# A change to a kernel

A Trainium2 kernel in raw Bass. Each change is traced through the code before it is run; then its result is given, and at the end why.

## The inputs

From the reference program:

~~~python
kernel_name = 'mk_adaln_d1_jaxref_r8_92bda3'
~~~

The reference program's inputs, by name, type and shape:

~~~text
L0_attn_x: float32 [4, 1024, 128]
L0_attn_Wq: float32 [128, 128]
L0_attn_Wk: float32 [128, 128]
L0_attn_Wv: float32 [128, 128]
L0_attn_Wo: float32 [128, 128]
L0_ffn_rw1: float32 [128, 128]
L0_ffn_rb1: float32 [128]
L0_ffn_rw2: float32 [128, 8]
L0_ffn_rb2: float32 [8]
L0_ffn_we1: float32 [8, 128, 512]
L0_ffn_be1: float32 [8, 512]
L0_ffn_we2: float32 [8, 512, 128]
L0_ffn_be2: float32 [8, 128]
L0_c: float32 [4, 128]
L0_wmod: float32 [128, 768]
~~~

## The kernel

This version passes the check below. Parts that the changes do not touch are left out, as marked.

~~~python
from contextlib import ExitStack
import concourse.bass as bass
import concourse.mybir as mybir
import numpy as np
F32 = mybir.dt.float32
BF16 = mybir.dt.bfloat16
I32 = mybir.dt.int32
ALU = mybir.AluOpType
ACT = mybir.ActivationFunctionType
AX = mybir.AxisListType
P = 128
B, S, D = 4, 1024, 128
HEADS, HD = 16, 8
NE, HID = 8, 512
NT = S // P
GH = 4
GROUPS = HEADS // GH
NG = B * GROUPS
GF = GH * HD
EPS = 1e-5
BANK = 512
TERMS = ((0, 0), (0, 1), (1, 0), (1, 1), (0, 2), (2, 0))
TERM_ROWS = len(TERMS) * HD
SCORE_ROWS = TERM_ROWS + 3
ROW_TILE = P // 2
STEPS = 16
ALL_STEPS = NG * STEPS
LEAD = 16
UNITS = GH * NT
ALL_UNITS = NG * UNITS
CHUNKS = 2 * NG
RING = 3
BANKS_S = 3
SETS = 3
ROUTE_BANKS = 2
HC = HID // P
EARLY = B - 1
ROOM = (EARLY * S // P, S // P)
TILES = (EARLY * 2 * S // P + NE - 1, 2 * S // P + NE - 1)
FIRST_ROOM = (0, NE * ROOM[0] + 1)
SLOT_TILES = FIRST_ROOM[1] + NE * ROOM[1] + 1
# ... lines 42 to 48 stand in the diff
W_UP, W_B1, W_B2, W_END = 0, HID, HID + HC, HID + HC + D
assert CLEARS * CLEAR == SLOT_TILES
PAD = 4
ROUTE = ("ctx0", "ctx1", "proj0", "proj1", "turn0", "turn1", "router0", "router1", "logits0", "logits1", "counts")
class Count:
    def __init__(self):
        self.seen = 0
    def at(self, n):
        self.seen = max(self.seen, n)
        return n
    def more(self, n=1):
        return self.at(self.seen + n)
    def back(self, n=None):
        n = self.seen if n is None else n
        self.seen -= n
        return -n
def build(nc, t):
    with ExitStack() as ctx:
        def sb(name, shape, dt=F32):
            return ctx.enter_context(nc.sbuf_tensor(name, shape, dt))
        def scratch(name, shape, dt):
            return nc.dram_tensor(name, shape, dt, kind="Internal").ap()
        k = {
# ... lines 72 to 78 stand in the diff
            "ident16": sb("ident16", [P, P], BF16),
            "rsqrt_exp": sb("rsqrt_exp", [P, NT]),
            "wo": sb("wo", [P, D]), "rw1": sb("rw1", [P, D]), "rw2": sb("rw2", [P, NE]),
            "rb1": sb("rb1", [P, 1]), "rb2": sb("rb2", [P, NE]),
            "before": sb("before", [P, P]),
            "v": sb("v", [P, NG, NT, GF]),
            "ctx": sb("ctx", [P, 2, NT, D]),
            "w_all": sb("w_all", [P, NE, W_END]),
            "w_down": sb("w_down", [P, NE, HC, D]),
            "weights_in": ctx.enter_context(nc.semaphore("weights_in")),
        }
        k["routing"] = routing(nc, ctx, k)
        with ExitStack() as operands:
            for name in ("q_set", "k_set"):
                k[name] = [operands.enter_context(nc.sbuf_tensor(f"{name}{i}", [P, 2, S], BF16)) for i in range(SETS)]
            k["v_grp"] = [operands.enter_context(nc.sbuf_tensor(f"v_grp{i}", [P, NT, GH, 32], F32))
                          for i in range(2)]
            k["set_in"] = [operands.enter_context(nc.semaphore(f"set_in{i}")) for i in range(SETS)]
            k["zero_rows"] = operands.enter_context(nc.sbuf_tensor("zero_rows", [P, CLEAR * SLOT_W], F32))
            k["slots_cleared"] = operands.enter_context(nc.semaphore("slots_cleared"))
            k["parts"] = [operands.enter_context(nc.sbuf_tensor(f"parts{i}", [P, 3, S], BF16)) for i in range(2)]
            for name in ("parts_ready", "parts_stored"):
                k[name] = operands.enter_context(nc.semaphore(name))
            prepare(nc, t, k)
            attend(nc, t, k)
        mix(nc, t, k)
LOADS = 4
def load_set(sp, k, group):
    i = group % SETS
    for dst, src in ((k["q_set"][i], k["q_terms"]), (k["k_set"][i], k["k_terms"])):
        for r in range(2):
            row = ROW_TILE * r
            sp.dma_start(dst[row:row + TERM_ROWS, :, :],
                         src[:, group, r].rearrange("t f u n -> t f (u n)")).then_inc(k["set_in"][i], 16)
def store_parts(sp, k, b):
    for qk, name in enumerate(("q_terms", "k_terms")):
        terms = k[name].rearrange("t (b g) r f u n -> t b (g r f u) n", b=B)
        sp.wait_ge(k["parts_ready"], qk + 1)
        for n, term in enumerate(TERMS):
            sp.dma_start(terms[n, b], k["parts"][qk][:, term[qk], :]).then_inc(k["parts_stored"], 16)
    sp.sem_inc(k["parts_ready"], -2)
def prepare(nc, t, k):
    with ExitStack() as ctx:
        def sb(name, shape, dt=F32):
            return ctx.enter_context(nc.sbuf_tensor(name, shape, dt))
        def sem(name):
            return ctx.enter_context(nc.semaphore(name))
        c_t = sb("c_t", [P, B])
        silu_c = sb("silu_c", [P, B])
        silu_cb = sb("silu_cb", [P, B, P])
        wmod = sb("wmod", [P, 6 * D])
        wq, wk, wv = sb("wq", [P, D]), sb("wk", [P, D]), sb("wv", [P, D])
        rope = sb("rope", [P, S])
        g_sign = sb("g_sign", [P, B * 2, D])
        g_size = sb("g_size", [P, B * 2, D])
        stats = sb("stats", [P, NT, 6])
        mean_var = sb("mean_var", [P, NT, 2])
        var_eps = sb("var_eps", [P, NT])
        scale = sb("scale", [P, NT])
        xn = sb("xn", [P, NT, D])
        xm = sb("xm", [P, NT, D])
        h = sb("h", [P, NT, D])
        h_t = sb("h_t1", [P, S])
        rot = [sb(f"rot{i}", [P, S]) for i in range(2)]
        rest = [sb(f"rest{i}", [P, S]) for i in range(2)]
# ... lines 144 to 156 left out
        pool_done = sem("prep_pool_done")
# ... lines 158 to 165 left out
        qk_ps_ready = sem("qk_ps_ready")
        v_ps_ready = sem("v_ps_ready")
        rot_ready = sem("rot_ready")
        part0_ready = sem("part0_ready")
        rest_ready = sem("rest_ready")
        part1_ready = sem("part1_ready")
        parts_ready = k["parts_ready"]
        block = ctx.enter_context(nc.Block())
        loads = [(c_t, t["c_t"]), (wmod, t["wmod"]), (wq, t["wq_t"]), (wk, t["wk_t"]), (wv, t["wv_t"]),
                 (rope, t["rope"])]
        later_loads = [(k["wo"], t["wo_t"]), (k["rw1"], t["rw1"]), (k["rw2"], t["rw2"]), (k["rb1"], t["rb1"]),
                       (k["rb2"], t["rb2"].to_broadcast([P, NE])), (k["before"], t["before"])]
        @block.sync
        def _(sp):
            for dst, src in loads:
                sp.dma_start(dst[:], src).then_inc(consts_in, 16)
            sp.dma_start(k["x"][:], t["x"].rearrange("b (t p) d -> p b t d", p=P)).then_inc(x_in, 16)
            for dst, src in later_loads:
                sp.dma_start(dst[:], src).then_inc(later_consts_in, 16)
            with sp.Fori(0, 2) as b:
                store_parts(sp, k, b)
            load_set(sp, k, 0)
            with sp.Fori(2, B - 1) as b:
                store_parts(sp, k, b)
            sp.wait_ge(later_consts_in, 16 * len(later_loads))
        @block.gpsimd
        def _(pool):
            own = Count()
            pool.memset(k["rsqrt_exp"][:], -0.5).then_inc(pool_done, 1)
            pool.memset(k["ident"][:], 0.0).then_inc(pool_done, 1)
            pool.memset(k["ident16"][:], 0.0).then_inc(pool_done, 1)
            pool.wait_ge(pool_done, own.more(3))
            for m in ("ident", "ident16"):
                pool.affine_select(out=k[m][:], in_=k[m][:], compare_op=ALU.not_equal, fill=1.0, base=0,
                                   pattern=[[-1, P]], channel_multiplier=1).then_inc(ident_ready, 1)
            pool.sem_inc(pool_done, own.back())
            var, normed = Count(), Count()
            def norm_scale():
                pool.wait_ge(var_ready, var.more())
                pool.tensor_tensor(scale[:], var_eps[:], k["rsqrt_exp"][:], ALU.pow).then_inc(scale_ready, 1)
                pool.sem_inc(var_ready, var.back())
            pool.sem_inc(h_used, 1)
            def modulate(b):
                shape = [P, NT // 2, D]
                for half in range(2):
                    tiles = slice(half * NT // 2, (half + 1) * NT // 2)
                    pool.wait_ge(xn_ready, normed.more())
                    pool.tensor_tensor(xm[:, tiles], xn[:, tiles], k["mod"][:, b, 1, :].unsqueeze(1).to_broadcast(shape),
                                       ALU.mult).then_inc(pool_done, 1)
                    pool.wait_ge(pool_done, own.more())
                    if half == 0:
                        pool.wait_ge(h_used, 1)
                        pool.sem_inc(h_used, -1)
                    else:
                        pool.sem_inc(xn_used, 1)
                    pool.tensor_tensor(h[:, tiles], xm[:, tiles], k["mod"][:, b, 0, :].unsqueeze(1).to_broadcast(shape),
                                       ALU.add).then_inc(h_ready, 1)
                pool.sem_inc(xn_ready, normed.back(2))
                pool.sem_inc(pool_done, own.back(2))
            for i in range(2):
# ... lines 226 to 232 stand in the diff
                norm_scale()
            modulate(B - 1)
        @block.scalar
        def _(act):
            act.wait_ge(consts_in, 16 * len(loads))
            act.activation(silu_c[:], c_t[:], ACT.Silu).then_inc(silu_c_ready, 1)
            h_t_ps, v_ps = Count(), Count()
            rotated, rests, stored = Count(), Count(), Count()
            act.sem_inc(parts_stored, 16 * 2 * len(TERMS))
            with act.Fori(0, B) as b:
                for c in range(2):
                    act.wait_ge(h_t_ps_ready, h_t_ps.more())
                    act.copy(h_t[:, c * BANK:(c + 1) * BANK],
                             ps_t[:, c * BANK:(c + 1) * BANK]).then_inc(h_t_ready, 1)
                act.wait_ge(parts_stored, stored.more(16 * 2 * len(TERMS)))
                for qk in range(2):
                    act.wait_ge(rot_ready, rotated.more())
                    act.copy(parts[qk][:, 0, :], rot[qk][:]).then_inc(part0_ready, 1)
                for qk in range(2):
                    act.wait_ge(rest_ready, rests.more())
                    act.copy(parts[qk][:, 1, :], rest[qk][:]).then_inc(part1_ready, 1)
                act.wait_ge(v_ps_ready, v_ps.more())
                v_of = k["v"].rearrange("p (b g) t f -> p b g t f", b=B)
                act.copy(v_of[:, b], ps_v[:].rearrange("p (t g f) -> p g t f", t=NT, g=GROUPS))
                act.sem_inc(h_t_ps_ready, h_t_ps.back(2))
                act.sem_inc(parts_stored, stored.back(16 * 2 * len(TERMS)))
                act.sem_inc(rot_ready, rotated.back(2))
                act.sem_inc(rest_ready, rests.back(2))
                act.sem_inc(v_ps_ready, v_ps.back(1))
        @block.vector
        def _(dve):
            own, scaled = Count(), Count()
            def link(ins):
                ins.then_inc(dve_done, 1)
                dve.wait_ge(dve_done, own.more())
            def norm_variance(b):
                for i in range(NT):
                    dve.bn_stats(stats[:, i, :], k["x"][:, b, i, :]).then_inc(dve_done, 1)
                dve.wait_ge(dve_done, own.more(NT))
                for i in range(NT):
                    dve.bn_aggr(mean_var[:, i, :], stats[:, i, :]).then_inc(dve_done, 1)
                dve.wait_ge(dve_done, own.more(NT))
                dve.tensor_scalar(var_eps[:], mean_var[:, :, 1], EPS, None, ALU.add).then_inc(var_ready, 1)
            def norm_rows(b):
                dve.wait_ge(scale_ready, scaled.more())
                dve.wait_ge(xn_used, 1)
                dve.sem_inc(xn_used, -1)
                for i in range(NT):
                    ins = dve.tensor_scalar(xn[:, i, :], k["x"][:, b, i, :], mean_var[:, i, 0:1],
                                            scale[:, i:i + 1], ALU.subtract, ALU.mult)
                    if i % 4 == 3:
                        ins.then_inc(xn_ready, 1)
                dve.sem_inc(dve_done, own.back())
                dve.sem_inc(scale_ready, scaled.back())
            dve.sem_inc(xn_used, 1)
            dve.wait_ge(x_in, 16)
            norm_variance(0)
            dve.wait_ge(silu_c_ready, 1)
            dve.tensor_copy(silu_cb[:], silu_c[:].unsqueeze(2).to_broadcast([P, B, P])).then_inc(silu_cb_ready, 1)
            norm_rows(0)
            mod = k["mod"][:].rearrange("p b s d -> p (b s d)")
            for b in range(B):
# ... lines 295 to 299 left out
            dve.wait_ge(dve_done, own.more(2 * B))
# ... lines 301 to 305 left out
            link(dve.tensor_scalar(one_c, one_c, 1.0, None, ALU.add))
            dve.scalar_tensor_tensor(out=gate, in0=g_sign[:], scalar=-1.0, in1=g_size[:], op0=ALU.add,
                                     op1=ALU.mult).then_inc(mod_ready, 1)
            dve.sem_inc(dve_done, own.back())
# ... lines 310 to 312 left out
            def split(b, norm_next):
# ... lines 314 to 316 left out
                for qk in range(2):
                    dve.wait_ge(qk_ps_ready, qk_ps.more())
                    dve.tensor_tensor(rot[qk][:], ps[1 + qk][:], rope[:], ALU.mult).then_inc(rot_ready, 1)
                for qk in range(2):
                    dve.wait_ge(part0_ready, part0.more())
                    dve.tensor_tensor(rest[qk][:], rot[qk][:], parts[qk][:, 0, :],
                                      ALU.subtract).then_inc(rest_ready, 1)
                for qk in range(2):
                    dve.wait_ge(part1_ready, part1.more())
                    dve.tensor_tensor(parts[qk][:, 2, :], rest[qk][:], parts[qk][:, 1, :],
                                      ALU.subtract).then_inc(parts_ready, 1)
                dve.sem_inc(qk_ps_ready, qk_ps.back())
                dve.sem_inc(part0_ready, part0.back())
                dve.sem_inc(part1_ready, part1.back())
# ... lines 331 to 336 left out
            with dve.Fori(0, B - 1) as b:
                split(b, True)
            split(B - 1, False)
        @block.tensor
        def _(pe):
            pe.wait_ge(silu_cb_ready, 1)
            pe.wait_ge(consts_in, 16 * len(loads))
            for b in range(B):
# ... lines 345 to 351 left out
            with pe.Fori(0, B):
                for i in range(NT):
                    if i % 4 == 0:
                        pe.wait_ge(h_ready, h_in.more())
# ... lines 356 to 358 left out
                pe.wait_ge(h_t_ready, h_t_in.more(2))
# ... lines 360 to 370 left out
                pe.sem_inc(h_ready, h_in.back(2))
                pe.sem_inc(h_t_ready, h_t_in.back(2))
# ... lines 373 to 392 left out
    order = [("negated", 0)] + [(0, place) for place in range(GH)] + [(1, 0)]
# ... lines 394 to 408 left out
def attend(nc, t, k):
    with ExitStack() as ctx:
        def sb(name, shape, dt=F32):
            return ctx.enter_context(nc.sbuf_tensor(name, shape, dt))
        def psum(name, shape, dt=F32):
            return ctx.enter_context(nc.psum_tensor(name, shape, dt))
        def sem(name):
            return ctx.enter_context(nc.semaphore(name))
# ... lines 417 to 443 left out
        spare = [part[:].rearrange("p a s -> p (a s)").bitcast(F32)[:, 0:S] for part in k["parts"]]
# ... lines 445 to 447 left out
        def _(sp):
# ... lines 449 to 456 left out
            def clear_slots(first, n):
                for i in range(first, min(first + n, CLEARS)):
                    sp.dma_start(clear[i], k["zero_rows"][:]).then_inc(k["slots_cleared"], 16)
# ... lines 460 to 470 left out
            store_parts(sp, k, B - 1)
# ... lines 472 to 483 left out
        def _(pool):
# ... lines 485 to 497 left out
            def split_max(g):
# ... lines 499 to 501 left out
                pool.wait_ge(max_step, max_steps.more())
                pool.tensor_tensor(max_rest[:], top[:], out[:, :, 0, :], ALU.subtract).then_inc(max_step, 1)
                pool.wait_ge(max_step, max_steps.more())
                pool.tensor_copy(out[:, :, 1, :], max_rest[:]).then_inc(max_step, 1)
                pool.wait_ge(max_step, max_steps.more())
# ... lines 507 to 558 left out
        def _(pe):
# ... lines 560 to 636 left out
            def route_slot(what, b):
                if what == "ctx0":
                    pe.wait_ge(r.ctx_ready, CHUNKS // B * (b + 1))
# ... lines 640 to 660 left out
        def _(act):
            def exp(s, place):
# ... lines 663 to 666 left out
                act.activation(probs[:, s % RING, place, :], ps_scores[n % BANKS_S][:], ACT.Exp,
                               scale=float(HD) ** -0.5).then_inc(slot_taken, 1)
# ... lines 669 to 721 left out
        def _(dve):
            def take_max(n):
                g, u, tile, c = n // UNITS, n // 2 % 2, n % UNITS // 4, n % 2
                dve.wait_ge(max_scores_ready, n + 1)
                dve.reduce_max(half_max[g % 2][:, c, 2 * u:2 * u + 2, tile],
                               ps_max[n % 2][:].rearrange("p (r n) -> p r n", r=2), axis=AX.X).then_inc(max_taken, 1)
# ... lines 728 to 778 left out
def routing(nc, ctx, k):
    def sb(name, shape, dt=F32):
        return ctx.enter_context(nc.sbuf_tensor(name, shape, dt))
    def sem(name):
        return ctx.enter_context(nc.semaphore(name))
    r = Routing()
    r.wo, r.rw1, r.rw2, r.rb1, r.rb2, r.before = (k[name] for name in ("wo", "rw1", "rw2", "rb1", "rb2", "before"))
    r.h = sb("h2", [P, NT, SLOT_W])
# ... lines 787 to 789 left out
    r.order = sb("order", [P, NE])
    r.lower = sb("lower", [P, NE, NE])
    r.tile_no = sb("tile_no", [P, max(TILES), NE])
    r.token = sb("token", [P, NT])
# ... lines 794 to 798 left out
    r.run = [sb(f"run{i}", [P, PAD + NT, NE]) for i in range(3)]
# ... lines 800 to 806 left out
    r.weight = sb("weight", [P, B, 2, NT])
    r.tiles_i, r.tiles_s, r.tiles_f = sb("tiles_i", [P, NE], I32), sb("tiles_s", [P, NE], I32), sb("tiles_f", [P, NE])
# ... lines 809 to 813 left out
    r.slot = sb("slot", [P, B, 2, NT], I32)
# ... lines 815 to 817 left out
    r.expert = sb("expert", [P, ALL_TILES], I32)
    r.tile_at = sb("tile_at", [P, ALL_TILES], I32)
# ... lines 820 to 835 left out
    r.destined = sem("destined")
    r.scattered = sem("scattered")
    return r
def route_buffers(r, sb, suffix, ctx_t=None, attn=None):
    r.ctx_t = sb(f"route_ctx_t{suffix}", [P, S]) if ctx_t is None else ctx_t
# ... lines 841 to 843 left out
    r.h_t, r.router_act = sb(f"route_h_t{suffix}", [P, S]), sb(f"router_act{suffix}", [P, S])
# ... lines 845 to 848 left out
def route_rows(eng, k, r, step, steps, parts):
    def mod(b, i, at):
        return k["mod"][:, b, i, :].unsqueeze(1).to_broadcast([P, at.stop - at.start, D])
    def by_parts(op):
# ... lines 853 to 855 left out
        eng.wait_ge(step, steps.more(parts))
    def gate(b):
        by_parts(lambda at: eng.tensor_tensor(r.gated[:, at], r.attn[:, at], mod(b, 2, at), ALU.mult))
    def residual(b):
        by_parts(lambda at: eng.tensor_tensor(k["x"][:, b, at], k["x"][:, b, at], r.gated[:, at], ALU.add))
        eng.sem_inc(r.x1_ready, 1)
    def norm(b, half):
        if half == 0:
            eng.wait_ge(r.scale_ready, b + 1)
        for i in range(half * NT // 2, (half + 1) * NT // 2):
            eng.tensor_scalar(r.xn[:, i, :], k["x"][:, b, i, :], r.mean_var[:, i, 0:1], r.scale[:, i:i + 1],
                              ALU.subtract, ALU.mult).then_inc(step, 1)
        eng.wait_ge(step, steps.more(NT // 2))
    def modulate(b):
        by_parts(lambda at: eng.tensor_tensor(r.xn[:, at], r.xn[:, at], mod(b, 4, at), ALU.mult))
    def shift(b):
        if b:
            eng.wait_ge(r.scattered, scattered_by(b - 1, 1))
        by_parts(lambda at: eng.tensor_tensor(r.h[:, at, 0:D], r.xn[:, at], mod(b, 3, at), ALU.add))
        eng.sem_inc(r.h_ready, 1)
    def update(b):
        by_parts(lambda at: eng.tensor_tensor(r.gated[:, at], r.h[:, at, 0:D], mod(b, 5, at), ALU.mult))
        by_parts(lambda at: eng.tensor_tensor(k["x"][:, b, at], k["x"][:, b, at], r.gated[:, at], ALU.add))
        eng.sem_inc(r.x2_ready, 1)
    rows = Steps()
    rows.gate = gate
    rows.residual = residual
    rows.norm = norm
    rows.modulate = modulate
    rows.shift = shift
    rows.update = update
    return rows
def route_on_pool(pool, k, r):
    def tables():
        pool.memset(r.ones[:], 1.0).then_inc(r.tables_ready, 1)
        pool.memset(r.both[:], 0.0).then_inc(r.tables_ready, 1)
        pool.memset(r.lower[:], 0.0).then_inc(r.tables_ready, 1)
        pool.memset(r.order[:], 0.0).then_inc(r.tables_ready, 1)
        pool.iota(r.token[:], [[P, NT]], base=0, channel_multiplier=1,
                  allow_small_or_imprecise_dtypes=True).then_inc(r.tables_ready, 1)
        pool.memset(r.h[:, :, D:], 0.0).then_inc(r.tables_ready, 1)
        for run in r.run:
            pool.memset(run[:], 0.0).then_inc(r.tables_ready, 1)
        pool.tensor_scalar(r.rb1_half[:], r.rb1[:], 0.5, None, ALU.mult).then_inc(r.tables_ready, 1)
        pool.wait_ge(r.tables_ready, 10)
        for e in range(NE):
            pool.memset(r.order[:, e:e + 1], float(NE - e)).then_inc(r.tables_ready, 1)
            pool.memset(r.lower[:, e, 0:max(e, 1)], float(e > 0)).then_inc(r.tables_ready, 1)
            for stage in range(2):
                for slot in (r.first_slot, r.next_slot):
                    pool.memset(slot[stage][:, e:e + 1],
                                float(P * (FIRST_ROOM[stage] + ROOM[stage] * e))).then_inc(r.tables_ready, 1)
        for n in range(max(TILES)):
            pool.memset(r.tile_no[:, n, :], float(n)).then_inc(r.tables_ready, 1)
        pool.wait_ge(r.tables_ready, r.TABLES)
    def scale(b):
        pool.wait_ge(r.var_ready, b + 1)
        pool.tensor_tensor(r.scale[:], r.var_eps[:], k["rsqrt_exp"][:], ALU.pow).then_inc(r.scale_ready, 1)
    def destinations(b, n):
        if n == 0:
# ... lines 916 to 922 stand in the diff
            pool.indirect_dma_start(k["slots"], bass.IndirectOffsetOnAxis(r.slot[:, b, n, i:i + 1], axis=0),
                                    r.h[:, i, :], None).then_inc(r.scattered, 16)
    def silu(half):
        for i in range(2):
            at = slice(half * BANK + i * BANK // 2, half * BANK + (i + 1) * BANK // 2)
            pool.tensor_tensor(r.router_act[:, at], r.router_act[:, at], r.router_in[:, at],
                               ALU.mult).then_inc(r.pool_step, 1)
        pool.wait_ge(r.pool_step, r.pool_steps.more(2))
        for i in range(2):
            at = slice(half * BANK + i * BANK // 2, half * BANK + (i + 1) * BANK // 2)
            pool.tensor_tensor(r.router_act[:, at], r.router_act[:, at], r.router_in[:, at],
                               ALU.add).then_inc(r.act_ready, 1)
    steps = Steps()
    steps.silu = silu
    steps.tables = tables
    steps.scale = scale
    steps.destinations = destinations
    steps.scatter = scatter
    return steps
def route_on_act(act, k, r, own_silu):
    to = {"ctx": r.ctx_t, "turn": r.h_t}
    def take(what, bank):
        if what == "counts":
            return act.copy(r.counted[:].rearrange("p k t e -> p (k t e)"), bank[:, 0:2 * (PAD + NT) * NE])
        half = int(what[-1])
        columns = slice(half * BANK, (half + 1) * BANK)
        tiles = slice(half * NT // 2, (half + 1) * NT // 2)
        if what[:-1] == "logits":
            return act.activation(r.logit_in[:, tiles].rearrange("p t e -> p (t e)"), bank[:, 0:NT // 2 * NE],
                                  ACT.Copy, scale=1.0 if own_silu else 0.5)
        if what[:-1] == "router":
            if own_silu:
                return act.activation(r.router_act[:, columns], bank[:], ACT.Silu, bias=r.rb1[:])
            act.activation(r.router_act[:, columns], bank[:], ACT.Tanh, bias=r.rb1_half[:], scale=0.5)
            return act.activation(r.router_in[:, columns], bank[:], ACT.Identity, bias=r.rb1[:])
        if what[:-1] == "proj":
            return act.copy(r.attn[:, tiles, :], bank[:].rearrange("p (t d) -> p t d", d=D))
        return act.copy(to[what[:-1]][:, columns], bank[:])
    def tanh(b):
        act.wait_ge(r.gap_ready, b + 1)
        act.activation(r.tanh_gap[:], r.gap[:], ACT.Tanh, scale=0.5).then_inc(r.tanh_ready, 1)
    steps = Steps()
    steps.take = take
    steps.tanh = tanh
    return steps
def route_places(eng, k, r, step, steps):
    wide = [P, NT, NE]
    def link(ins):
        ins.then_inc(step, 1)
        eng.wait_ge(step, steps.more())
    def total(out, of, f4, f2):
        link(eng.tensor_tensor(f4, of[..., 0:4], of[..., 4:8], ALU.add))
        link(eng.tensor_tensor(f2, f4[..., 0:2], f4[..., 2:4], ALU.add))
        link(eng.tensor_tensor(out, f2[..., 0], f2[..., 1], ALU.add))
    def slots(b, stage):
        room = r.next_slot[stage]
        before, of, back = r.counted[:, 0, PAD:], r.counted[:, 1], 1
        for run in r.run:
            link(eng.tensor_tensor(run[:, PAD:], of[:, PAD:], of[:, PAD - back:PAD + NT - back], ALU.add))
            of, back = run[:], 2 * back
        link(eng.tensor_tensor(r.place_in[:], before, of[:, PAD - 1:PAD + NT - 1], ALU.add))
        link(eng.tensor_tensor(r.place_all[:], r.place_in[:], room[:].unsqueeze(1).to_broadcast(wide), ALU.add))
        eng.tensor_tensor(room[:], room[:], of[:, PAD + NT - 1], ALU.add).then_inc(step, 1)
        for n in range(2):
            eng.tensor_tensor(r.place_of[:, n], r.chosen[:, n], r.place_all[:], ALU.mult).then_inc(step, 1)
        eng.wait_ge(step, steps.more(3))
# ... lines 989 to 991 left out
    def weights(b):
        eng.wait_ge(r.tanh_ready, b + 1)
        eng.tensor_scalar(r.weight[:, b, 0, :], r.tanh_gap[:], 0.5, 0.5, ALU.mult, ALU.add).then_inc(step, 1)
        eng.tensor_scalar(r.weight[:, b, 1, :], r.tanh_gap[:], -0.5, 0.5, ALU.mult, ALU.add).then_inc(step, 1)
        eng.wait_ge(step, steps.more(2))
# ... lines 997 to 1000 left out
def route_on_dve(dve, k, r):
    step, steps = r.dve_step, r.dve_steps
    def link(ins):
        ins.then_inc(step, 1)
        dve.wait_ge(step, steps.more())
    def stats(b, tile):
# ... lines 1007 to 1009 left out
        steps.more()
    def variance(b):
# ... lines 1012 to 1014 left out
        dve.wait_ge(step, steps.more(NT))
        dve.tensor_scalar(r.var_eps[:], r.mean_var[:, :, 1], EPS, None, ALU.add).then_inc(r.var_ready, 1)
# ... lines 1017 to 1019 left out
    def add_bias():
        link(dve.tensor_tensor(r.logit[:], r.logit_in[:], r.rb2[:].unsqueeze(1).to_broadcast(wide), ALU.add))
    def top(n):
        of = r.logit if n == 0 else r.left
        link(dve.tensor_reduce(r.top[n][:], of[:], axis=AX.X, op=ALU.max))
        link(dve.tensor_tensor(r.cand[0][:], of[:], over_e(r.top[n]), ALU.is_equal))
    def first_of(n):
        link(dve.tensor_tensor(r.cand[1][:], r.cand[0][:], r.order[:].unsqueeze(1).to_broadcast(wide), ALU.mult))
        link(dve.tensor_reduce(r.first[n][:], r.cand[1][:], axis=AX.X, op=ALU.max))
    def choose(n):
        link(dve.tensor_tensor(r.chosen[:, n], r.cand[1][:], over_e(r.first[n]), ALU.is_equal))
        if n == 0:
            link(dve.scalar_tensor_tensor(out=r.left[:], in0=r.chosen[:, 0], scalar=-3e38, in1=r.logit[:],
                                          op0=ALU.mult, op1=ALU.add))
    def both():
        dve.tensor_tensor(r.both[:, PAD:, :], r.chosen[:, 0], r.chosen[:, 1], ALU.add).then_inc(r.both_ready, 1)
# ... lines 1036 to 1048 left out
    def tiles(stage):
# ... lines 1050 to 1053 left out
        link(dve.tensor_scalar(r.tiles_i[:], r.start[:], float(P - 1), None, ALU.add))
# ... lines 1055 to 1058 left out
        link(dve.tensor_reduce(r.start[:], r.lower_tiles[:], axis=AX.X, op=ALU.add))
        dve.tensor_tensor(r.end[:], r.start[:], r.tiles_f[:], ALU.add).then_inc(step, 1)
        dve.tensor_scalar(r.skip[:], r.tiles_f[:], -1.0, float(ROOM[stage]), ALU.mult, ALU.add).then_inc(step, 1)
        dve.wait_ge(step, steps.more(2))
        link(dve.tensor_tensor(r.ended[:, 0:n], r.end[:].unsqueeze(1).to_broadcast(wide), number, ALU.is_le))
        dve.tensor_reduce(r.expert_f[:, 0:n], r.ended[:, 0:n], axis=AX.X, op=ALU.add).then_inc(step, 1)
        dve.tensor_tensor(r.skipped[:, 0:n], r.ended[:, 0:n], r.skip[:].unsqueeze(1).to_broadcast(wide),
                          ALU.mult).then_inc(step, 1)
        dve.wait_ge(step, steps.more(2))
        link(dve.tensor_reduce(r.tile_f[:, 0:n], r.skipped[:, 0:n], axis=AX.X, op=ALU.add))
        link(dve.tensor_tensor(r.tile_f[:, 0:n], r.tile_f[:, 0:n], number[:, :, 0], ALU.add))
        link(dve.tensor_scalar(r.tile_f[:, 0:n], r.tile_f[:, 0:n], float(NE * ROOM[stage]),
                               float(FIRST_ROOM[stage]), ALU.min, ALU.add))
        dve.tensor_copy(r.tile_at[:, at:at + n], r.tile_f[:, 0:n]).then_inc(r.tiles_ready, 1)
        dve.tensor_scalar(r.expert[:, at:at + n], r.expert_f[:, 0:n], float(NE - 1), None,
                          ALU.min).then_inc(r.tiles_ready, 1)
    made = Steps()
    made.choice = choice
    made.stats = stats
    made.variance = variance
    made.tiles = tiles
    return made
def route_on_pe(pe, k, r):
    SOURCES = {"proj0": "ctx0", "proj1": "ctx1", "router0": "turn0", "router1": "turn1", "logits0": "router0",
               "logits1": "router1"}
    def source(what):
        return SOURCES.get(what)
    def run(what, b, bank):
        if what == "counts":
            n = (PAD + NT) * NE
            both = r.both[:].rearrange("p t e -> p (t e)")
            pe.matmul(bank[:, 0:n], r.before[:], both, start=True, stop=True)
            return pe.matmul(bank[:, n:2 * n], r.ones[:], both, start=True, stop=True)
        half = int(what[-1])
        if what[:-1] == "logits":
            for i in range(NT // 2):
                tile = half * NT // 2 + i
                ins = pe.matmul(bank[:, i * NE:(i + 1) * NE], r.router_act[:, tile * P:(tile + 1) * P], r.rw2[:],
                                start=True, stop=True)
            return ins
        if what[:-1] == "router":
            return pe.matmul(bank[:], r.rw1[:], r.h_t[:, half * BANK:(half + 1) * BANK], start=True, stop=True)
        for i in range(NT // 2):
            tile = half * NT // 2 + i
            out = bank[:, i * P:(i + 1) * P]
            if what[:-1] == "ctx":
                ins = pe.transpose(out, k["ctx"][:, b % 2, tile, :], k["ident"][:])
            elif what[:-1] == "turn":
                ins = pe.transpose(out, r.h[:, tile, 0:D], k["ident"][:])
            else:
                ins = pe.matmul(out, r.ctx_t[:, tile * P:(tile + 1) * P], r.wo[:], start=True, stop=True)
        return ins
    steps = Steps()
    steps.source = source
    steps.run = run
    return steps
def route_in_mix(n):
    return {0: ("ctx0", "ctx1"), 2: ("proj0", "proj1"), 13: ("turn0", "turn1"), 15: ("router0", "router1"),
            17: ("logits0", "logits1"), 21: ("counts",)}.get(n, ())
def mix(nc, t, k):
    with ExitStack() as ctx:
        def sb(name, shape, dt=F32):
            return ctx.enter_context(nc.sbuf_tensor(name, shape, dt))
        def psum(name, shape, dt=F32):
            return ctx.enter_context(nc.psum_tensor(name, shape, dt))
        def sem(name):
            return ctx.enter_context(nc.semaphore(name))
        w_all, w_down = k["w_all"], k["w_down"]
        w_tile = [sb(f"w_tile{i}", [P, W_END]) for i in range(WRING)]
        slots_in = [sb(f"slots_in{i}", [P, SLOT_W]) for i in range(QRING)]
# ... lines 1129 to 1135 stand in the diff
        ps_down = [psum(f"ps_down{i}", [P, BANK]) for i in range(2)]
        ps_r = [psum(f"ps_route{i}", [P, BANK]) for i in range(ROUTE_BANKS)]
        slots_loaded = [sem(f"slots_loaded{i}") for i in range(QRING)]
        slots_turned = sem("slots_turned")
        slots_t_ready = sem("slots_t_ready")
        w_ready = sem("w_ready")
        up_ready = sem("up_ready")
# ... lines 1143 to 1149 stand in the diff
        route_ready = sem("route_bank_ready")
        route_taken = sem("route_bank_taken")
        out_ready = sem("out_ready")
        gated_ready = sem("gated_ready")
        second_ready = sem("second_ready")
        out_stored = sem("out_stored")
        r = route_buffers(k["routing"], sb, "_mix")
        LATE = B - 1
        gated_weight = rows[1]
        COMBINE_AT = (TILES[0] + 7, TILES[0] + 12)
        GATED_AT = TILES[0] + 18
        block = ctx.enter_context(nc.Block())
        def y_sent(tile):
            return [(i, 16 * len(range(i, tile, YRING))) for i in range(YRING)]
# ... lines 1164 to 1175 stand in the diff
                for half in range(2):
                    part = slice(half * NT // 2, (half + 1) * NT // 2)
                    for n in range(2):
                        sp.dma_start(rows[b % EARLY][n][:, part], y_rows[n, b, :, part]).then_inc(rows_in[b % EARLY][half], 16)
            def store_out(b):
                for half in range(2):
                    part = slice(half * NT // 2, (half + 1) * NT // 2)
                    sp.wait_ge(out_ready, 2 * b + half + 1)
                    sp.dma_start(out[b, :, part], k["x"][:, b, part]).then_inc(out_stored, 16)
            sp.wait_ge(r.tiles_ready, 2)
            sp.wait_ge(r.scattered, scattered_by(EARLY - 1, 1))
            for n in range(ALL_TILES):
                if n == TILES[0]:
                    sp.wait_ge(r.tiles_ready, 4)
                    sp.wait_ge(r.scattered, scattered_by(LATE, 1))
                load(n)
                if n == TILES[0] + 12:
                    for i, sent in y_sent(TILES[0]):
                        sp.wait_ge(y_out[i], sent)
                    for b in range(EARLY):
                        load_rows(b)
            store_out(0)
            store_out(1)
            for i, sent in y_sent(ALL_TILES):
                sp.wait_ge(y_out[i], sent)
            load_rows(LATE)
            store_out(2)
            store_out(LATE)
            sp.wait_ge(out_stored, 16 * 2 * B)
# ... lines 1205 to 1226 stand in the diff
                for choice, at in enumerate((24, 30)):
                    if n == at:
                        route.destinations(LATE, choice)
                    if at <= n < at + NT // 2:
                        route.scatter(LATE, choice, (2 * (n - at), 2 * (n - at) + 1))
            for half in range(2):
                part = slice(half * NT // 2, (half + 1) * NT // 2)
                pool.wait_ge(rows_in[LATE % EARLY][half], 16 * 2 * (LATE // EARLY + 1))
                if half == 0:
                    pool.wait_ge(gated_ready, 2)
                second = rows[LATE % EARLY][1][:, part]
                pool.tensor_tensor(second, second, gated_weight[1][:, part], ALU.mult).then_inc(second_ready, 1)
        @block.scalar
        def _(act):
            route = route_on_act(act, k, r, own_silu=True)
            def turned_rows(n):
                act.wait_ge(slots_turned, n + 1)
                act.copy(slots_t[n % 2][:], ps_t[n % 2][:, 0:P]).then_inc(slots_t_ready, 1)
            def hidden(n):
                act.wait_ge(up_ready, n + 1)
                for c in range(HC):
                    ins = act.activation(hid[n % 2][:, c, :], ps_up[n % 2][:, c * P:(c + 1) * P], ACT.Silu,
                                         bias=w_tile[n % WRING][:, W_B1 + c:W_B1 + c + 1])
                ins.then_inc(hid_ready, 1)
            turned_rows(0)
            turned_rows(1)
            hidden(0)
            for n in range(ALL_TILES):
                if n + 2 < ALL_TILES:
                    turned_rows(n + 2)
                if n + 1 < ALL_TILES:
                    hidden(n + 1)
                for what in route_in_mix(n):
                    act.wait_ge(route_ready, ROUTE.index(what) + 1)
                    route.take(what, ps_r[ROUTE.index(what) % ROUTE_BANKS]).then_inc(route_taken, 1)
                    if what == "counts":
                        route.tanh(LATE)
        @block.vector
        def _(dve):
            route = route_on_dve(dve, k, r)
            late = route_rows(dve, k, r, r.dve_step, r.dve_steps, 1)
            places = route_places(dve, k, r, r.dve_step, r.dve_steps)
            def expert(n):
                return dve.value_load(r.expert[0:1, n:n + 1], min_val=0, max_val=NE - 1)
            def copy_w(n, e):
                if n >= WRING:
                    dve.wait_ge(y_ready, n - WRING + 1)
                dve.tensor_copy(w_tile[n % WRING][:], w_all[:, e, :]).then_inc(w_ready, 1)
            def add_bias(n):
                dve.wait_ge(down_ready, n + 1)
                if n >= YRING:
                    dve.wait_ge(y_out[n % YRING], 16 * (n // YRING))
                dve.tensor_tensor(y[n % YRING][:], ps_down[n % 2][:, 0:D], w_tile[n % WRING][:, W_B2:W_END],
                                  ALU.add).then_inc(y_ready, 1)
            def link(ins):
                ins.then_inc(combine_step, 1)
                dve.wait_ge(combine_step, combine_steps.more())
            def weigh(b, n, part):
                if n == 0:
                    for half in range(part.start * 2 // NT, part.stop * 2 // NT):
# ... lines 1287 to 1290 left out
            def add_choices(b, part):
                first, second = (rows[b % EARLY][n][:, part] for n in range(2))
                link(dve.tensor_tensor(first, first, second, ALU.add))
# ... lines 1294 to 1297 left out
            def add_to_x(b, part, halves):
                if part.start == 0:
                    dve.wait_ge(r.x2_ready, b + 1)
                dve.tensor_tensor(k["x"][:, b, part], k["x"][:, b, part], rows[b % EARLY][0][:, part],
                                  ALU.add).then_inc(out_ready, halves)
# ... lines 1303 to 1308 left out
            def add_late(half):
# ... lines 1310 to 1317 left out
                link(dve.tensor_tensor(x, x, first, ALU.add))
                dve.wait_ge(second_ready, half + 1)
                dve.tensor_tensor(x, x, second, ALU.add).then_inc(out_ready, 1)
# ... lines 1321 to 1324 left out
            for n in range(ALL_TILES):
                later = n + WRING - 1
                if later < ALL_TILES:
                    e = expert(later)
                add_bias(n)
                if later < ALL_TILES:
# ... lines 1331 to 1386 left out
        def _(pe):
            route = route_on_pe(pe, k, r)
            def turn_slots(n):
                pe.wait_ge(slots_loaded[n % QRING], 16 * (n // QRING + 1))
                pe.transpose(ps_t[n % 2][:, 0:P], slots_in[n % QRING][:, 0:D], k["ident"][:]).then_inc(slots_turned, 1)
            def up(n):
                pe.wait_ge(w_ready, n + 1)
                pe.wait_ge(slots_t_ready, n + 1)
# ... lines 1395 to 1423 left out
            for n in range(ALL_TILES):
                if n + 2 < ALL_TILES:
                    turn_slots(n + 2)
                if n + 1 < ALL_TILES:
# ... lines 1428 to 1434 left out
    order, angle, is_sin = [], [], []
# ... lines 1436 to 1443 left out
def rope_table():
    _, angle, is_sin = head_order()
    freqs = np.exp(np.arange(0, HD, 2, dtype=np.float32) * np.float32(-np.log(10000.0) / HD)).astype(np.float32)
    angles = (np.arange(S, dtype=np.float32)[None, :] * freqs[angle][:, None]).astype(np.float32).astype(np.float64)
    return np.where(is_sin[:, None] == 1, -np.sin(angles), np.cos(angles)).astype(np.float32)
def kernel(**inputs):
# ... lines 1450 to 1452 left out
    order, _, _ = head_order()
# ... lines 1454 to 1464 left out
    t["out"] = nc.dram_tensor("out", (B, S, D), F32, kind="ExternalOutput").ap()
    build(nc, t)
    return run_bass_kernel_spmd(nc, [{f"in_{name}": a for name, a in arrays.items()}], core_ids=[0]).results[0]["out"]
~~~

## The check

Each version is built for the chip and then run in the instruction-level simulator with its race detector on. The run must end, and the outputs must be finite and agree with the reference within bounds. A version can fail by a data race, a semaphore race, a deadlock, NaN or inf, wrong values, a read of memory that it has not written, or a refusal by the build. The simulator fills memory that was never written with NaN and refuses most reads of bytes that still belong to an earlier tile. The race detector takes semaphore waits and drains, with what follows from them, as order. Queue order serves between TensorE's matmuls and transposes, except in the row-tile case below; on another engine it does not order a compute instruction's write after an earlier compute instruction's read, whatever the distance. It also counts as data races, when nothing orders them, two engines on one PSUM bank and 32-partition quadrant, reads included; two matmuls from different row tiles of one tiling mode into one bank and quadrant; and two Pool instructions in which different Q7 cores both read or both write the same 16 partitions, the cores being counted from each operand's start partition. A wait on an engine's compute instruction covers its earlier compute instructions. Most reads of SBUF or PSUM bytes last written under another tensor's name are refused, padding included.

## Change 1, to the kernel above

~~~diff
--- before.py
+++ after.py
@@ -42,7 +42,9 @@
 ALL_TILES = sum(TILES)
 SLOT_W = D + 1
 WRING = 4
-QRING = 8
+QRING = 12
+NOWHERE = 1 << 24
+Y_ROWS = 2 * B * S
 YRING = 8
 CLEAR = 6
 CLEARS = SLOT_TILES // CLEAR
@@ -72,7 +74,7 @@
             "q_terms": scratch("q_terms", [len(TERMS), NG, 2, HD, 2, S], BF16),
             "k_terms": scratch("k_terms", [len(TERMS), NG, 2, HD, 2, S], BF16),
             "slots": scratch("slots", [SLOT_TILES * P, SLOT_W], F32),
-            "y_rows": scratch("y_rows", [YRING + 2 * B * S, D], F32),
+            "y_rows": scratch("y_rows", [Y_ROWS, D], F32),
             "x": sb("x_sb", [P, B, NT, D]),
             "mod": sb("mod", [P, B, 6, D]),
             "ident": sb("ident", [P, P]),
@@ -226,7 +228,10 @@
                 pool.memset(k["v_grp"][i][:], 0.0).then_inc(zeros_ready, 1)
                 if i == 0:
                     norm_scale()
-            pool.memset(k["zero_rows"][:], 0.0)
+            pool.memset(k["zero_rows"][:], 0.0).then_inc(pool_done, 1)
+            pool.wait_ge(pool_done, own.more())
+            pool.memset(k["zero_rows"][:].rearrange("p (r w) -> p r w", w=SLOT_W).bitcast(I32)[:, :, D:], NOWHERE)
+            pool.sem_inc(pool_done, own.back())
             pool.wait_ge(mod_ready, 1)
             with pool.Fori(0, B - 1) as b:
                 modulate(b)
@@ -916,7 +921,7 @@
             pool.wait_ge(r.slot_ready, b + 1)
         if b or n:
             pool.wait_ge(r.scattered, scattered_by(b, n - 1))
-        pool.tensor_scalar(r.h[:, :, D], r.token[:], float(YRING + S * (B * n + b)), None, ALU.add).then_inc(r.destined, 1)
+        pool.tensor_scalar(r.h[:].bitcast(I32)[:, :, D], r.token[:], float(S * (B * n + b)), None, ALU.add).then_inc(r.destined, 1)
         pool.wait_ge(r.destined, 2 * b + n + 1)
     def scatter(b, n, tiles):
         for i in tiles:
@@ -1129,7 +1134,6 @@
         slots_t = [sb(f"slots_t{i}", [P, P]) for i in range(2)]
         hid = [sb(f"hid{i}", [P, HC, P]) for i in range(2)]
         y = [sb(f"y{i}", [P, D]) for i in range(YRING)]
-        y_to = [sb(f"y_to{i}", [P, 1], I32) for i in range(YRING)]
         rows = [[sb(f"rows{i}_{n}", [P, NT, D]) for n in range(2)] for i in range(EARLY)]
         ps_t = [psum(f"ps_slots_t{i}", [P, BANK]) for i in range(2)]
         ps_up = [psum(f"ps_up{i}", [P, BANK]) for i in range(2)]
@@ -1143,7 +1147,6 @@
         hid_ready = sem("hid_ready")
         down_ready = sem("down_ready")
         y_ready = sem("y_ready")
-        y_to_ready = sem("y_to_ready")
         y_out = [sem(f"y_out{i}") for i in range(YRING)]
         rows_in = [[sem(f"rows_in{i}_{half}") for half in range(2)] for i in range(EARLY)]
         combine_step, combine_steps = sem("combine_step"), Count()
@@ -1164,12 +1167,11 @@
         @block.sync
         def _(sp):
             tiles = k["slots"].rearrange("(n p) w -> n p w", p=P)
-            y_rows = k["y_rows"][YRING:, :].rearrange("(n b t p) d -> n b p t d", n=2, b=B, p=P)
+            y_rows = k["y_rows"].rearrange("(n b t p) d -> n b p t d", n=2, b=B, p=P)
             out = t["out"].rearrange("b (t p) d -> b p t d", p=P)
             def load(n):
                 if n >= QRING:
-                    sp.wait_ge(y_to_ready, n - QRING + 1)
-                    sp.wait_ge(slots_t_ready, n - QRING + 1)
+                    sp.wait_ge(y_out[(n - QRING) % YRING], 16 * ((n - QRING) // YRING + 1))
                 at = sp.value_load(r.tile_at[0:1, n:n + 1], min_val=0, max_val=SLOT_TILES - 1)
                 sp.dma_start(slots_in[n % QRING][:], tiles[at]).then_inc(slots_loaded[n % QRING], 16)
             def load_rows(b):
@@ -1205,22 +1207,14 @@
         @block.gpsimd
         def _(pool):
             route = route_on_pool(pool, k, r)
-            def address(n):
+            def send(n):
                 pool.wait_ge(slots_loaded[n % QRING], 16 * (n // QRING + 1))
-                if n >= YRING:
-                    pool.wait_ge(y_out[n % YRING], 16 * (n // YRING))
-                pool.tensor_scalar(y_to[n % YRING][:], slots_in[n % QRING][:, D:], float(n % YRING), None,
-                                   ALU.max).then_inc(y_to_ready, 1)
-            def send(n):
-                pool.wait_ge(y_to_ready, n + 1)
                 pool.wait_ge(y_ready, n + 1)
-                pool.indirect_dma_start(k["y_rows"], bass.IndirectOffsetOnAxis(y_to[n % YRING][:, 0:1], axis=0),
-                                        y[n % YRING][:], None).then_inc(y_out[n % YRING], 16)
-            address(0)
-            address(1)
+                to = slots_in[n % QRING][:].bitcast(I32)[:, D:]
+                pool.indirect_dma_start(k["y_rows"], bass.IndirectOffsetOnAxis(to, axis=0),
+                                        y[n % YRING][:], None, bounds_check=Y_ROWS - 1,
+                                        oob_is_err=False).then_inc(y_out[n % YRING], 16)
             for n in range(ALL_TILES):
-                if n + 2 < ALL_TILES:
-                    address(n + 2)
                 send(n)
                 if n == 6:
                     route.scale(LATE)
~~~

### Trace

1. Hunks in order.
 - Constants: `QRING` 8 to 12, `NOWHERE = 1 << 24`, `Y_ROWS = 2 * B * S` = 8192.
 - `y_rows` loses its first `YRING` dump rows and becomes [8192, 128].
 - `zero_rows`: the clearing memset now signals `pool_done`, and a second memset puts `NOWHERE` as int32 into column D of each of its 6 rows.
 - `destinations`: column D of `r.h` is now int32, with no `YRING` offset.
 - The `y_to` tiles and `y_to_ready` go away.
 - The reader view of `y_rows` loses its offset.
 - `load(n)` waits on `y_out` in place of `y_to_ready` and `slots_t_ready`.
 - `address` goes away; `send` takes its offsets from `slots_in` column D with a bounds check.

2. The `zero_rows` memsets. `own` stands at 0 after `pool.sem_inc(pool_done, own.back())` that follows the `affine_select`s. The first memset raises `pool_done` to 1, and `pool.wait_ge(pool_done, own.more())` waits for 1. So the overlapping second write is ordered by completion. `own.back()` gives -1 and the semaphore returns to 0. In `modulate(b)`, `own` again goes 1, 2 and back by 2 each trip, so the loop starts from the same value as before.

3. Is the second memset, which signals nothing, ordered before its reader? The readers are the `clear_slots` DMAs in `attend`. After the memset Pool runs `modulate`, whose instructions signal `pool_done` and `h_ready`. Waits on those instructions cover earlier Pool work, and the block in `prepare` ends before `attend` begins. The operand is [128, 6, 1] int32, step 129 elements, 4-byte aligned, in SBUF, legal for Pool. The view is of the same tensor, so the name does not change. `1 << 24` is a power of two and survives any fp32 path exactly.

4. Do the cleared DRAM rows line up with rows of 129 words? The definition of `clear` lies in left-out lines. The DMA source is the flat [P, 6*129] `zero_rows`, and 43 clears of 6 tiles make 258 = `SLOT_TILES`. A row-contiguous view with 6 rows per partition is what these shapes fit, but the defining line is not printed. This remains a small residual risk.

5. The destinations. `token` is fp32 holding p + 128*t, and the scalar is `float(S * (B * n + b))`, at most 7*1024 = 7168. The largest result is 7168 + 1023 = 8191, exact in fp32 and converted on the write to int32. `r.h[:].bitcast(I32)[:, :, D]` is [128, 8] with step 129, matching the [128, 8] input. The scatter then copies `r.h[:, i, :]` as F32 to F32, without a cast, so the integer bits travel unchanged. As floats they are subnormals, never NaN patterns; `NOWHERE` is 0x01000000, a tiny normal number. The wait on `r.scattered` before the overwrite is untouched, and other printed readers of `r.h` take `0:D`.

6. Does anything still interpret column D as a float? `address` was the printed reader (`ALU.max`), and it is gone. `turn_slots` reads `slots_in[...][:, 0:D]`. Only `send` reads column D, through `bitcast(I32)[:, D:]`, shape [128, 1], the same shape as the offset operand of `scatter`.

7. Row coverage. Writers use 1024*(4n + b) + token; the reader view is `(n b t p) d` over 8192 rows with token = 128*t + p. Both lost the offset of 8 together. Every (n, b, token) is scattered once, so all 8192 rows are written. Padding rows carry 16777216 > 8191 = `bounds_check`, and with `oob_is_err=False` those rows are dropped. Could the product of index and row length wrap? 2^24 * 128 = 2^31 would wrap a signed 32-bit number if computed before the compare. The bound is stated in rows, so the compare falls on the index; the Trainium skill does not say how the check is implemented. Skipping also removes the repeated destinations that the dump rows had.

8. Reuse of `slots_in`. For `load(12)`, m = 0: wait `y_out[0]` >= 16, the completion of send 0. For `load(20)`, m = 8: `y_out[0]` >= 32, send 8. For `load(77)`, m = 65: `y_out[1]` >= 16*9 = 144, send 65 (tiles 1, 9, ..., 65 are nine). Send m read the offsets from `slots_in[m % 12]`, and its full 16 means that DMA is done. The other reader is the PE transpose of tile m. `send` waits `y_ready >= m + 1`; the add behind it waits `down_ready`, which follows `up(m)`, and `up` waits `slots_t_ready >= m + 1`, which ACT raises after `slots_turned`. The dropped `slots_t_ready` wait is implied. Some down-projection lines are left out, but `add_bias` consumes that result.

9. Can increments of two sends mix on one `y_out`? Send m+8 needs `y_ready >= m + 9`, and `add_bias(m+8)` first waits `y_out[m % 8] >= 16*((m+8)//8)`, exactly send m's full count. So only one send per semaphore is in flight, and the skill's warning about two DMAs sharing a semaphore does not bite. `slots_loaded[n % 12]` is likewise single: load n+12 waits for send n, which itself waited for load n.

10. Waits removed with `address`. Its `y_out` wait guarded `y_to`, now gone; `y[n % 8]` keeps its guard in `add_bias`. `send` gained `slots_loaded[n % QRING] >= 16 * (n // QRING + 1)`, which orders the offset read.

11. Deadlock. TILES = (55, 23), 78 in all. Formerly `load(n)` needed `address(n-8)`, which Pool issued after `send(n-11)`. Now it needs `send(n-12)`, earlier in Pool's order. PE at trip n turns tile n+2, requiring send n-10; DVE at trip n already requires send n-8. After `send(6)` Pool stops in `route.scale(LATE)`; loads reach 18 and DVE can reach add 8 as before. At n = 55 SP waits for the late scatter, issued by Pool around trips 24 to 33; `load(54)` needed only send 42. At n = 67, `load(67)` waits for send 55, and the following `y_sent(55)` asks for sends 0 to 54, all fed by existing loads. No cycle appears.

12. Space. Four more `slots_in` cost 4*516 = 2064 bytes per partition; the eight `y_to` go. The total cannot be formed from the printed lines, and the growth is small. Semaphores grow by four less one.

13. Forecast: no fault was found. The riskiest new access is the reload of `slots_in` against the indirect DMA still using its offsets, closed by `sp.wait_ge(y_out[(n - QRING) % YRING], 16 * ((n - QRING) // YRING + 1))`. Left over are the unseen `clear` view and the handling of an index of 2^24. The version is expected to pass.

Verdict before the run: it passes the check (chance of passing: 80 in 100).

### Result

The version passed the check. It also gave the right result on a Trainium2 chip.

## Why change 1 passed

A near version failed with a data race:

~~~text
RaceCondition: Single-core race (core 0)
WRITE(y_rows) without proper synchronization with prior op WRITE(y_rows) that updates y_out7 to 16, but this WRITE only waited on y_out7 >= 0. Both are SDMA packets (numbered per (queue, engine) ring, over the whole run, in the order their producers registered them): prior is packets on SWDGE queue 0 (qPoolDynamic) engines 8,9,10,11,12,13,14,15 (#55 on engine 0); current is packets on SWDGE queue 0 (qPoolDynamic) engines 8,9,10,11,12,13,14,15 (#57 on engine 0): the two DMAs spray these bytes over their engines differently (or the simulator does not know which engine moves which byte of one of  [cut]
[cut]
~~~

From that version to this one (the hunks that bear on the fault; 3 others are left out):

~~~diff
--- before.py
+++ after.py
@@ -44,4 +44,6 @@
 WRING = 4
 QRING = 12
+NOWHERE = 1 << 24
+Y_ROWS = 2 * B * S
 YRING = 8
 CLEAR = 6
@@ -227,5 +229,8 @@
                 if i == 0:
                     norm_scale()
-            pool.memset(k["zero_rows"][:], 0.0)
+            pool.memset(k["zero_rows"][:], 0.0).then_inc(pool_done, 1)
+            pool.wait_ge(pool_done, own.more())
+            pool.memset(k["zero_rows"][:].rearrange("p (r w) -> p r w", w=SLOT_W).bitcast(I32)[:, :, D:], NOWHERE)
+            pool.sem_inc(pool_done, own.back())
             pool.wait_ge(mod_ready, 1)
             with pool.Fori(0, B - 1) as b:
@@ -1208,5 +1213,6 @@
                 to = slots_in[n % QRING][:].bitcast(I32)[:, D:]
                 pool.indirect_dma_start(k["y_rows"], bass.IndirectOffsetOnAxis(to, axis=0),
-                                        y[n % YRING][:], None).then_inc(y_out[n % YRING], 16)
+                                        y[n % YRING][:], None, bounds_check=Y_ROWS - 1,
+                                        oob_is_err=False).then_inc(y_out[n % YRING], 16)
             for n in range(ALL_TILES):
                 send(n)
~~~

Most fragile is where the padding rows of expert tiles go. Cleared slot rows hold no token, yet `send` hands all 128 rows of `y` to its DMA. The first kernel raised each offset with `float(n % YRING)` under `ALU.max`, so padding went to row `n % YRING`, and `address` waited on `y_out[n % YRING]` before that row was used again. The change deletes this.

What now keeps padding rows apart is the int32 memset of `NOWHERE` into column D of `zero_rows`, with `bounds_check=Y_ROWS - 1, oob_is_err=False` in `send`: 16777216 exceeds 8191, so those rows are not written. Real destinations are distinct.

The near version lacked both. Its cleared column stayed 0, so the padding of different sends aimed at row 0. The message shows two writes of `y_rows`: the prior one updates `y_out7` to 16 and the later waited only for `y_out7 >= 0`. Both are on the Pool's software queue. The message as cut gives no row, so row 0 is the likely place. Sends fewer than eight tiles apart use different `y_out` semaphores, and for the reported pair nothing makes the later one wait for the earlier.

The rule comes from the message, and the Trainium skill's DMA page agrees: two DMAs through one engine that write the same bytes are not ordered without a wait for completion.

The trace in hindsight. The forecast was right. Step 7 decided it: padding carries 16777216, above 8191, and is dropped, while each real row is written once. It did not ask what sends on different semaphores would do to a shared padding row; step 9 covers only sends sharing one `y_out`, and step 13 ranked the `slots_in` reload above this.

One slip: step 5 says "As floats they are subnormals", but index 0 is plain zero; the other values up to 8191 are subnormal. The remaining counts hold on recount, including 258 tiles, 144 for `load(77)` and 2064 bytes.

Step 4 rested on the left-out `clear` view, and step 7 left the index product open; the passing simulator run and the right chip result settle both for this input.

To carry over. When per-transfer dump rows are removed from a scatter, check where the padding offsets now point, and whether sends signalling different semaphores could write the same row with no wait between them.
